# Reworked hand-over from the convolution to the adapter matmul: weight staging for the first slot, the last channel pair, and the order of the first slot's matmuls

A Trainium2 kernel in raw Bass, reviewed for correctness before it was run.

## The reference

~~~python
import numpy as np
import jax
import jax.numpy as jnp
def _softmax(x, axis=-1):
    return jax.nn.softmax(x, axis=axis)
def _gelu(x):
    return jax.nn.gelu(x, approximate=True)
def _silu(x):
    return jax.nn.silu(x)
def _sigmoid(x):
    return jax.nn.sigmoid(x)
def _layernorm(x, axis=-1, eps=1e-05):
    m = jnp.mean(x, axis=axis, keepdims=True)
    v = jnp.var(x, axis=axis, keepdims=True)
    return (x - m) / jnp.sqrt(v + eps)
def _scatter_add(tgt, idx, src, axis=0):
    return tgt.at[idx].add(src)
def _segment_sum(src, seg, n):
    return jax.ops.segment_sum(src, seg, n)
kernel_name = 'mk_cond_resid_d2_seqx_r4_3362b5'
def setup_inputs(seed: int=0):
    np.random.seed(seed)
    _w = jnp.asarray
    def _rec_inputs():
        import jax
        import jax.numpy as jnp
        _rk = jax.random.key(seed)
        x = -0.0003929 + 0.9999 * jax.random.normal(jax.random.fold_in(_rk, 1), (32, 64, 1024), jnp.float32)
        _lenS = 64 - jax.random.randint(jax.random.fold_in(_rk, 7), (32,), 0, max(1, 64 // 4) + 1, jnp.int32)
        _lenS2 = 64 - jax.random.randint(jax.random.fold_in(_rk, 8), (32,), 0, max(1, 64 // 4) + 1, jnp.int32)
        itok_B_8_3872 = jax.random.randint(jax.random.fold_in(_rk, 11), (32,), 8, 3873, jnp.int32)
        itok_B_3_7 = jax.random.randint(jax.random.fold_in(_rk, 12), (32,), 3, 8, jnp.int32)
        return (x, itok_B_8_3872, itok_B_3_7)
    x, itok_B_8_3872, itok_B_3_7 = _rec_inputs()
    def _L0_cond_setup():
        import math
        import jax, jax.numpy as jnp
        import numpy as np
        H, N, B, L = (64, 64, 16, 1024)
        DT_MIN, DT_MAX = (0.001, 0.1)
        def _get_kernel(log_dt, C, log_A_real, A_imag, length):
            Cc = C[..., 0] + 1j * C[..., 1]
            dt = jnp.exp(log_dt)
            A = -jnp.exp(log_A_real) + 1j * A_imag
            dtA = A * dt[:, None]
            P = dtA[:, :, None] * jnp.arange(length, dtype=jnp.float32)
            Cs = Cc * (jnp.exp(dtA) - 1.0) / A
            K = 2.0 * jnp.einsum('hn,hnl->hl', Cs, jnp.exp(P)).real
            return K
        key = jax.random.key(seed)
        ks = jax.random.split(key, 6)
        u = jax.random.normal(ks[0], (B, H, L), dtype=jnp.float32)
        length = jax.random.randint(ks[1], (B,), 0, L)
        log_dt = jax.random.uniform(ks[2], (H,), dtype=jnp.float32) * (math.log(DT_MAX) - math.log(DT_MIN)) + math.log(DT_MIN)
        C = jax.random.normal(ks[3], (H, N, 2), dtype=jnp.float32)
        log_A_real = jnp.log(0.5 * jnp.ones((H, N), dtype=jnp.float32))
        A_imag = math.pi * jnp.broadcast_to(jnp.arange(N, dtype=jnp.float32), (H, N))
        D = jax.random.normal(ks[4], (H,), dtype=jnp.float32)
        return {'u': u, 'length': length, 'log_dt': log_dt, 'C': C, 'log_A_real': log_A_real, 'A_imag': A_imag, 'D': D}
    _L0_cond_all = _L0_cond_setup()
    _L0_cond_in = {k: v for k, v in _L0_cond_all.items() if k in ('log_dt', 'C', 'log_A_real', 'A_imag', 'D')}
    del _L0_cond_all
    def _L1_cond_setup():
        import jax, jax.numpy as jnp
        import numpy as np
        MAX_LORAS, OUT, IN = (8, 1024, 1024)
        B, S = (4, 512)
        key = jax.random.key(seed)
        k1, k2, k3 = jax.random.split(key, 3)
        x = jax.random.normal(k1, (B, S, IN), dtype=jnp.float32)
        weight = jax.random.normal(k2, (MAX_LORAS, OUT, IN), dtype=jnp.float32) * 0.02
        adapter_ids = jax.random.randint(k3, (B,), 0, MAX_LORAS, dtype=jnp.int32)
        return {'x': x, 'weight': weight, 'adapter_ids': adapter_ids}
    _L1_cond_all = _L1_cond_setup()
    _L1_cond_in = {k: v for k, v in _L1_cond_all.items() if k in ('weight',)}
    del _L1_cond_all
    return {'x': x, 'itok_B_8_3872': itok_B_8_3872, 'itok_B_3_7': itok_B_3_7, 'L0_cond_log_dt': _L0_cond_in['log_dt'], 'L0_cond_C': _L0_cond_in['C'], 'L0_cond_log_A_real': _L0_cond_in['log_A_real'], 'L0_cond_A_imag': _L0_cond_in['A_imag'], 'L0_cond_D': _L0_cond_in['D'], 'L1_cond_weight': _L1_cond_in['weight']}
def reference(x, itok_B_8_3872, itok_B_3_7, L0_cond_log_dt, L0_cond_C, L0_cond_log_A_real, L0_cond_A_imag, L0_cond_D, L1_cond_weight):
    import jax
    import jax.numpy as jnp
    def _L0_cond_ref(u, length, log_dt, C, log_A_real, A_imag, D):
        import math
        import jax, jax.numpy as jnp
        import numpy as np
        H, N, B, L = (64, 64, 16, 1024)
        DT_MIN, DT_MAX = (0.001, 0.1)
        def _get_kernel(log_dt, C, log_A_real, A_imag, length):
            Cc = C[..., 0] + 1j * C[..., 1]
            dt = jnp.exp(log_dt)
            A = -jnp.exp(log_A_real) + 1j * A_imag
            dtA = A * dt[:, None]
            P = dtA[:, :, None] * jnp.arange(length, dtype=jnp.float32)
            Cs = Cc * (jnp.exp(dtA) - 1.0) / A
            K = 2.0 * jnp.einsum('hn,hnl->hl', Cs, jnp.exp(P)).real
            return K
        Bq, Hq, Lq = u.shape
        mask = (jnp.arange(Lq) < length[:, None]).astype(u.dtype)
        u_m = u * mask[:, None, :]
        kernel = _get_kernel(log_dt, C, log_A_real, A_imag, Lq)
        n = 2 * Lq
        k_f = jnp.fft.rfft(kernel, n=n)
        u_f = jnp.fft.rfft(u_m, n=n)
        y = jnp.fft.irfft(u_f * k_f, n=n)[..., :Lq]
        y = y + u_m * D[:, None]
        return y * mask[:, None, :]
    def _L1_cond_ref(x, weight, adapter_ids):
        import jax, jax.numpy as jnp
        import numpy as np
        MAX_LORAS, OUT, IN = (8, 1024, 1024)
        B, S = (4, 512)
        w = weight[adapter_ids]
        return jnp.einsum('bsi,boi->bso', x, w)
    x = x + _L0_cond_ref(x, itok_B_8_3872, L0_cond_log_dt, L0_cond_C, L0_cond_log_A_real, L0_cond_A_imag, L0_cond_D)
    x = x + _L1_cond_ref(x, L1_cond_weight, itok_B_3_7)
    return x
_drawn_inputs = setup_inputs
def setup_inputs(seed=0):
    import zlib
    import numpy as np
    out = dict(_drawn_inputs(seed))
    spreads = {'L0_cond_log_A_real': (-0.6931471824645996, 0.2)}
    factors = {}
    for name, (base, spread) in spreads.items():
        noise = np.random.default_rng([zlib.crc32(name.encode()), seed]).standard_normal(out[name].shape)
        drawn = base * np.exp(spread * noise) if base else spread * noise
        out[name] = jnp.asarray(drawn.astype(out[name].dtype))
    for name, factor in factors.items():
        out[name] = (out[name] * factor).astype(out[name].dtype)
    return out
~~~

## The kernel before

This version passed the check below.

Parts that the change does not touch are left out, as marked.

~~~python
import math
from contextlib import ExitStack
import concourse.bass as bass
from concourse import mybir
class Chain:
    def __init__(self, engine, semaphore):
        self.engine, self.semaphore, self.base, self.n = engine, semaphore, 0, 0
    def turn(self, base):
        self.base, self.n = base, 0
    def mark(self, instruction):
        self.n += 1
        instruction.then_inc(self.semaphore, 1)
    def link(self, instruction):
        self.mark(instruction)
        self.engine.wait_ge(self.semaphore, self.base + self.n)
def ssm_conv_then_adapter_kernel(nc, x_in, control_in, params_in, w_in, out):
    f32, f32r, f16, i32 = mybir.dt.float32, mybir.dt.float32r, mybir.dt.float16, mybir.dt.int32
    ALU = mybir.AluOpType
    ACT = mybir.ActivationFunctionType
    AX = mybir.AxisListType.X
    P = 128
    B, H, L = out.shape
    N = P // 2
    NA = w_in.shape[0]
    NB = L // P
    COL = NB * B
    GH = 8
    NG = H // GH
    NPAIR = GH // 2
    S = 32
    KROW = L + P
    COPIES = 32
    RUN = P // COPIES
    Q = 4
    CQ = NB // Q
    SLOTS = (B + NA) // 2
    SURE = B // 2
    POS = 2 * (SLOTS + 1)
    FIELDS = 8
    F_B0, F_B1, F_FIRST, F_ADAPTER, F_TWO, F_ACTIVE, F_NUMBER, F_ODD = range(FIELDS)
    EARLY_QUARTERS = (2, 5)
    WARM_START, WARM_MIDDLE = 26, 12
    PEEL = 4
    HALF = L // 2
    SCALED = 3
    INV_2PI = 1.0 / (2.0 * math.pi)
    TWO_PI_HI = 6.28125
    TWO_PI_LO = 2.0 * math.pi - TWO_PI_HI
    PI_BELOW = 3.141592
    TWO_PI = 2.0 * math.pi
    HALF_BELOW = PI_BELOW / TWO_PI
    LOG2E = 1.0 / math.log(2.0)
    LN2_HI = 0.693359375
    LN2_LO = math.log(2.0) - LN2_HI
    ctx = ExitStack()
    with ctx:
        def sem(name):
            return ctx.enter_context(nc.semaphore(name))
        def tile(where, name, shape, dt=f32):
            return where.enter_context(nc.sbuf_tensor(name, shape, dt))
        z = tile(ctx, "z", [P, H, COL])
        z_group = z[:, :, :].rearrange("p (g h) n -> p g (h n)", g=NG)
        z_pair = z[:, :, :].rearrange("p (k e) n -> p k e n", e=2)
        z_hcb = z[:, :, :].rearrange("p h (c b) -> p c h b", c=NB)
        mask = tile(ctx, "mask", [P, NB, B])
        ident = tile(ctx, "ident", [P, P])
        table = tile(ctx, "table", [1, (SLOTS + 1) * FIELDS], i32)
        with ExitStack() as early:
            tile(early, "lower_quarters_of_w_hi", [P, NB // 2, L])
            w_raw_early = tile(early, "w_raw_early", [P, NB // 2, L])
        w_hi = tile(ctx, "w_hi", [P, NB, L], f32r)
        with ExitStack() as early:
            skip_row = tile(early, "skip_row", [P, GH])
            k_scaled = tile(early, "k_scaled", [S, GH, S])
            ones = tile(early, "ones", [P, P])
            scratch = tile(early, "scratch", [P, 10 * H])
            magnitude = tile(early, "magnitude", [P, NPAIR, 2 * COL])
            tile(early, "rest_of_lower_quarters_of_w_lo", [P, NB // 2 * L - GH * S - GH - P - 10 * H - NPAIR * 2 * COL])
            x16 = tile(early, "x16", [P, 2, 2, GH * COL], f16)
        w_lo = tile(ctx, "w_lo", [P, NB, L], f32r)
        with ExitStack() as early:
            mag = tile(early, "mag", [P, 2, H, S])
            phase = tile(early, "phase", [P, 2, GH, S])
            turns = tile(early, "turns", [P, 2, GH, S], i32)
            sine = tile(early, "sine", [P, 2, GH, S])
            factor = tile(early, "factor", [P, 2, GH, S])
            swapped = tile(early, "swapped", [P, GH, S])
            left = tile(early, "left", [P, GH, S])
            k_tile = tile(early, "k_tile", [S, GH, S, 2], f16)
            ctl = tile(early, "ctl", [P, 1024])
        w_raw = tile(ctx, "w_raw", [P, NB, L])
        def raw(s, q):
            if isinstance(s, int) and s == 0 and q < 2:
                return w_raw_early[:, CQ * (1 - q):CQ * (2 - q), :]
            return w_raw[:, CQ * q:CQ * (q + 1), :]
        with ExitStack() as early:
            strips = tile(early, "strips", [P, NPAIR, 2, L])
            mid = tile(early, "mid", [P, 2, 2, COL])
            small = tile(early, "small", [P, 38 * H])
        strips16 = strips[:, :, :, :].bitcast(f16).rearrange("p k e (d m two) -> p k e two d m", two=2, d=NB)
        z_hi = tile(ctx, "z_hi", [P, 2, NB, P], f32r)
        z_lo = tile(ctx, "z_lo", [P, 2, NB, P], f32r)
        o_tile = tile(ctx, "o_tile", [P, 2, L])
        taken = [0]
        def small_tile(n, dt=f32, parts=P):
            v = small[0:parts, taken[0]:taken[0] + n]
            taken[0] += n
            assert taken[0] <= 38 * H
            return v if dt == f32 else v.bitcast(dt)
        params = small_tile(6 * H)
        exponent = params[:, 0:2 * H]
# ... lines 112 to 148 left out
        at = [0]
        def ctl_tile(n, dt=f32, parts=B):
            v = ctl[0:parts, at[0]:at[0] + n]
            at[0] += n
# ... lines 153 to 174 left out
        banks = [ctx.enter_context(nc.psum_tensor(f"bank{i}", [P, 512], f32)) for i in range(8)]
# ... lines 176 to 180 left out
        k_row = nc.dram_tensor("k_row", [H, KROW], f32, kind="Internal")
        k_rows = k_row[:, P:KROW].rearrange("(g h) (a b) -> g a h b", g=NG, a=S)
        k_dram = nc.dram_tensor("k_padded", [H, COPIES, KROW], f32, kind="Internal")
# ... lines 184 to 189 left out
        consts = sem("consts")
        dve_step, pool_step = sem("dve_step"), sem("pool_step")
        dre_ready = sem("dre_ready")
        e_ready = sem("e_ready")
# ... lines 194 to 196 left out
        coef_ready = sem("coef_ready")
        least_ready, slots_placed = sem("least_ready"), sem("slots_placed")
        table_rows, table_ready = sem("table_rows"), sem("table_ready")
        angle_step = sem("angle_step")
        angle_ready, sine_ready = sem("angle_ready"), sem("sine_ready")
        factor_ready, swap_ready = sem("factor_ready"), sem("swap_ready")
        left_ready = sem("left_ready")
        skip_ready = sem("skip_ready")
# ... lines 205 to 208 left out
        k_made, k_scaled_ready = sem("k_made"), sem("k_scaled_ready")
        k_hi_ready, k_out = sem("k_hi_ready"), sem("k_out")
        k_stored, k_copied = sem("k_stored"), sem("k_copied")
        first_copied = [sem(f"first_copied{k}") for k in range(NPAIR)]
        zeros_ready, zeros_stored = sem("zeros_ready"), sem("zeros_stored")
        strip_in = [[sem(f"strip_in{k}_{e}") for e in range(2)] for k in range(NPAIR)]
        conv_done = sem("conv_done")
        masked = sem("masked")
        added, added_last = sem("added"), sem("added_last")
        early_hi_ready, early_lo_ready = sem("early_hi_ready"), sem("early_lo_ready")
        raw_in = [sem(f"raw_in{q}") for q in range(Q)]
        diag_ready = sem("diag_ready")
        w_hi_ready, w_lo_ready = sem("w_hi_ready"), sem("w_lo_ready")
        w_used = sem("w_used")
        z_hi_ready, z_lo_ready = sem("z_hi_ready"), sem("z_lo_ready")
        out_act, out_dve = sem("out_act"), sem("out_dve")
        stored = [sem("stored0"), sem("stored1")]
        all_stored = sem("all_stored")
        NCONST = 17
        block = ctx.enter_context(nc.Block())
        def field(engine, s, f, top):
            return engine.value_load(table[0:1, bass.ds(s * FIELDS + f, 1)], min_val=0, max_val=top)
        def slot_loop(engine, body):
            for s in range(1, PEEL):
                body(s, s % 2, s // 2)
            with engine.Fori(PEEL // 2, SURE // 2) as t:
                for par in range(2):
                    body(2 * t + par, par, t)
            with engine.Fori(SURE // 2, SLOTS // 2) as t:
                for par in range(2):
                    active = field(engine, 2 * t + par, F_ACTIVE, 1)
                    with engine.If(active == 1):
                        body(2 * t + par, par, t)
        def last_slot(engine, body):
            but_two = engine.value_load(table[0:1, SLOTS * FIELDS + F_NUMBER:SLOTS * FIELDS + F_NUMBER + 1],
                                  min_val=SURE - 2, max_val=SLOTS - 2)
            odd = field(engine, SLOTS, F_ODD, 1)
            with engine.If(odd == 1):
# ... lines 247 to 250 left out
        def _(sp):
# ... lines 252 to 260 left out
            def copy_rows(g):
                sp.wait_ge(k_stored, 16 * (g + 1))
                sp.dma_start(k_dram[g * GH:(g + 1) * GH].rearrange("h q n -> q h n"),
                             k_row[g * GH:(g + 1) * GH].unsqueeze(0).to_broadcast([COPIES, GH, KROW])
                             ).then_inc(k_copied, 16)
            def copy_first_rows(k):
                sp.wait_ge(k_stored, 16)
                sp.dma_start(k_dram[2 * k:2 * k + 2].rearrange("h q n -> q h n"),
                             k_row[2 * k:2 * k + 2].unsqueeze(0).to_broadcast([COPIES, 2, KROW])
                             ).then_inc(first_copied[k], 16)
            def load_strips(g, k):
                if g == 0:
                    sp.wait_ge(first_copied[k], 16)
                else:
                    sp.wait_ge(conv_done, (g - 1) * NPAIR + k + 1)
                for e in range(2):
                    sp.dma_start(strips[:, k, e, :], strip_source(g * GH + 2 * k + e)).then_inc(strip_in[k][e], 16)
            def load_weights(s, adapter, q):
                if not (isinstance(s, int) and s == 0):
                    sp.wait_ge(w_lo_ready, Q * (s - 1) + q + 1)
                sp.dma_start(raw(s, q).rearrange("p c n -> p (c n)"),
                             w_in[bass.ds(adapter, 1), q].rearrange("o p n -> (o p) n")
                             ).then_inc(raw_in[q], 16)
            sp.wait_ge(zeros_stored, 16)
            for k in range(NPAIR):
                copy_first_rows(k)
            for g in range(NG - 1):
                if g > 0:
                    sp.wait_ge(k_copied, 16 * g)
                for k in range(NPAIR):
                    load_strips(g, k)
                    if k == 1:
                        copy_rows(g + 1)
                if g in EARLY_QUARTERS:
                    if g == EARLY_QUARTERS[0]:
                        sp.wait_ge(least_ready, 1)
                        first_adapter = sp.value_load(least_adapter[0:1, 0:1], min_val=0, max_val=NA - 1)
                    load_weights(0, first_adapter, EARLY_QUARTERS.index(g))
            sp.wait_ge(k_copied, 16 * (NG - 1))
            for k in range(NPAIR):
                load_strips(NG - 1, k)
            sp.wait_ge(table_ready, 1)
            for q in (2, 3):
                load_weights(0, first_adapter, q)
            def weights_ahead(s):
                first = field(sp, s, F_FIRST, 1)
                adapter = field(sp, s, F_ADAPTER, NA - 1)
                with sp.If(first == 1):
                    for q in range(Q):
                        load_weights(s, adapter, q)
                with sp.Else():
                    for q in range(Q):
                        sp.wait_ge(raw_in[q], 16 * s)
                        sp.sem_inc(raw_in[q], 16)
            def store_slot(s, par):
# ... lines 316 to 319 left out
                sp.wait_ge(out_dve, s + 1)
                sp.dma_start(out[bass.ds(b0, 1)].rearrange("o h n -> (o h) n"),
                             o_tile[0:H, par, :]).then_inc(stored[par], 16)
                sp.dma_start(out[bass.ds(b1, 1)].rearrange("o h n -> (o h) n"),
                             o_tile[H:P, par, :], cond=two == 1).then_inc(stored[par], 16)
            def slot(s, par, t):
                weights_ahead(s + 1)
                store_slot(s - 1, 1 - par)
# ... lines 328 to 337 left out
        def _(pool):
# ... lines 339 to 371 left out
            PER = 2
            def left_factor(g):
                chain.turn(base + PER * g)
                pool.wait_ge(factor_ready, g + 1)
                if not (isinstance(g, int) and g == 0):
                    pool.wait_ge(k_made, g)
                nc.gpsimd.tensor_copy(skip_row[0:1, :], d_row[0:1, bass.ds(g * GH, GH)]).then_inc(skip_ready, 1)
                chain.link(nc.gpsimd.tensor_tensor(left[:, :, :], factor[:, 0, :, :],
                                                   alpha[:, bass.ds(g * GH, GH)].unsqueeze(2).to_broadcast([P, GH, S]),
                                                   ALU.mult))
                pool.wait_ge(swap_ready, 2 * (g + 1))
                chain.link(nc.gpsimd.tensor_tensor(swapped[:, :, :], swapped[:, :, :],
                                                   beta[:, bass.ds(g * GH, GH)].unsqueeze(2).to_broadcast([P, GH, S]),
                                                   ALU.mult))
                nc.gpsimd.tensor_tensor(left[:, :, :], left[:, :, :], swapped[:, :, :], ALU.add).then_inc(left_ready, 1)
            def add_masked(g, pairs=range(NPAIR)):
                pool.wait_ge(x_loaded, g + 1)
                for k in pairs:
                    n = g * NPAIR + k
                    pool.wait_ge(masked, 2 * (n + 1))
                    nc.gpsimd.tensor_tensor(z_pair[:, bass.ds(n, 1)].rearrange("p o e n -> p (o e n)"),
                                            z_pair[:, bass.ds(n, 1)].rearrange("p o e n -> p (o e n)"),
                                            mid[:, k % 2, :, :].rearrange("p e n -> p (e n)"), ALU.add).then_inc(added, 1)
            left_factor(0)
            left_factor(1)
            left_factor(2)
            add_masked(0, [0, 1])
            with pool.Fori(1, NG - 2) as g:
                left_factor(g + 2)
                add_masked(g - 1, [2, 3])
                add_masked(g, [0, 1])
            add_masked(NG - 3, [2, 3])
            def add_identity(s, quarters=range(Q)):
                for q in quarters:
                    pool.wait_ge(raw_in[q], 16 * (s + 1))
                    for c in range(CQ * q, CQ * (q + 1)):
                        diagonal = raw(s, q)[:, c - CQ * q, c * P:(c + 1) * P]
                        nc.gpsimd.tensor_tensor(diagonal, diagonal,
                                                ident[:, :], ALU.add).then_inc(diag_ready, 1)
            add_masked(NG - 2, [0])
            add_identity(0, [0, 1])
            add_masked(NG - 2, [1, 2, 3])
            add_masked(NG - 1, [0, 1, 2])
            add_identity(0, [2, 3])
            def slot(s):
                first = field(pool, s, F_FIRST, 1)
                with pool.If(first == 1):
                    add_identity(s)
                with pool.Else():
                    pool.wait_ge(diag_ready, NB * s)
                    pool.sem_inc(diag_ready, NB)
            pool.wait_ge(table_ready, 1)
            with pool.Fori(1, SLOTS) as s:
                slot(s)
        @block.scalar
        def _(act):
            def scaled_magnitudes(g):
                for h in range(g * GH, (g + 1) * GH):
                    last = nc.scalar.activation(mag[:, :, h, :], power.rearrange("p (e s) -> p e s", e=2), ACT.Exp,
                                                scale=dre[:, h:h + 1])
                last.then_inc(mag_ready, 1)
            def rest_of_magnitudes():
                act.wait_ge(e_ready, 1)
# ... lines 435 to 441 left out
            def sines(g):
                act.wait_ge(angle_ready, g + 1)
                if not (isinstance(g, int) and g == 0):
                    act.wait_ge(factor_ready, g)
                nc.scalar.activation(sine[:, :, :, :].rearrange("p e h s -> p (e h s)"),
                                     phase[:, :, :, :].rearrange("p e h s -> p (e h s)"),
                                     ACT.Sin, bias=halfpi, scale=TWO_PI).then_inc(sine_ready, 1)
            def exchange(g):
                act.wait_ge(factor_ready, g + 1)
                if not (isinstance(g, int) and g == 0):
                    act.wait_ge(left_ready, g)
# ... lines 453 to 471 left out
            def x_high(g):
# ... lines 473 to 475 left out
                nc.scalar.activation(x16[:, bass.ds(g % 2, 1), 0, :].rearrange("p o n -> p (o n)"),
                                     z_group[:, bass.ds(g, 1), :].rearrange("p o n -> p (o n)"), ACT.Copy,
                                     scale=x_scale[:, bass.ds(g, 1)]).then_inc(x_hi_ready, 1)
            sines(0)
            act.wait_ge(zeros_ready, 1)
# ... lines 481 to 506 left out
            sum_x(3)
            with act.Fori(4, NG) as g:
                sines(g)
                exchange(g)
                x_high(g - 1)
                k_high(g)
                store_k(g)
                sum_x(g)
            x_high(NG - 1)
            def split_high(s, quarters=range(Q)):
                for q in quarters:
                    act.wait_ge(diag_ready, NB * s + CQ * (q + 1))
                    if not (isinstance(s, int) and s == 0):
                        act.wait_ge(w_used, Q * (s - 1) + q + 1)
                    elif q >= 2:
                        act.wait_ge(w_lo_ready, Q - q)
                    cs = slice(CQ * q, CQ * (q + 1))
                    nc.scalar.copy(w_hi[:, cs, :].rearrange("p c n -> p (c n)"),
                                   raw(s, q).rearrange("p c n -> p (c n)")).then_inc(w_hi_ready, 1)
            def high_parts(b, par, channels, done):
                for j in range(2):
                    nc.scalar.copy(z_hi[:, par, :, j * H + channels.start:j * H + channels.stop],
                                   z_hcb[:, :, channels, bass.ds(b[j], 1)].rearrange("p c h o -> p c (h o)")
                                   ).then_inc(done, 1)
            def gather_high(s, par):
                b = [field(act, s, f, B - 1) for f in (F_B0, F_B1)]
                if not (isinstance(s, int) and s < 2):
                    act.wait_ge(w_used, Q * (s - 1))
                high_parts(b, par, slice(0, H), z_hi_ready)
            def finish(s, par, t):
                act.wait_ge(w_used, Q * (s + 1))
                if not (isinstance(t, int) and t == 0):
                    act.wait_ge(stored[par], 32 * t)
                nc.scalar.copy(o_tile[:, par, 0:HALF], slot_ps[par][0][:, :]).then_inc(out_act, 1)
            def slot(s, par, t):
                gather_high(s, par)
                first = field(act, s, F_FIRST, 1)
                with act.If(first == 1):
                    split_high(s)
                with act.Else():
                    act.wait_ge(w_hi_ready, Q * s)
                    act.sem_inc(w_hi_ready, Q)
                finish(s - 1, 1 - par, t - 1 + par)
            def finish_last(m, par):
                act.wait_ge(w_used, Q * (m + 2))
                act.wait_ge(stored[par], 16 * (m + (1 - par)))
                nc.scalar.copy(o_tile[:, par, 0:HALF], slot_ps[par][0][:, :]).then_inc(out_act, 1)
            split_high(0, [0, 1])
            act.wait_ge(table_ready, 1)
            first_slot = [field(act, 0, f, B - 1) for f in (F_B0, F_B1)]
            act.wait_ge(added, (NG - 1) * NPAIR)
            act.wait_ge(conv_done, (NG - 1) * NPAIR + 2)
            high_parts(first_slot, 0, slice(0, H - GH), early_hi_ready)
            act.wait_ge(added, NG * NPAIR - 1)
            act.wait_ge(added_last, 1)
            high_parts(first_slot, 0, slice(H - GH, H), z_hi_ready)
            split_high(0, [2, 3])
            slot_loop(act, slot)
            last_slot(act, finish_last)
        @block.vector
        def _(dve):
            v = nc.vector
            chain = Chain(dve, dve_step)
            link = chain.link
            steps = Chain(dve, angle_step)
            scale_chain = Chain(dve, scale_step)
            def expm1_parts(x, n):
# ... lines 574 to 581 left out
                link(v.tensor_scalar(scale2[:, 0:n], k, 127.0, float(1 << 23), ALU.add, ALU.mult))
            def reduce_angle(r, k, x, limits, last):
                link(v.tensor_scalar(k, x, INV_2PI, None, ALU.mult))
                link(v.scalar_tensor_tensor(x, k, -TWO_PI_HI, x, ALU.mult, ALU.add))
                link(v.scalar_tensor_tensor(r, k, -TWO_PI_LO, x, ALU.mult, ALU.add))
                last(v.tensor_scalar(r, r, *limits, ALU.max, ALU.min))
            v.memset(mid[0:H, 0, 0, 0:P], 0.0).then_inc(zeros_ready, 1)
            dve.wait_ge(params_loaded, 16)
            expm1_parts(exponent, 2 * H)
# ... lines 591 to 610 left out
            def factors(g):
                dve.wait_ge(sine_ready, g + 1)
                dve.wait_ge(mag_ready, min(g, SCALED) + 1 if isinstance(g, int) else SCALED + 1)
                if not (isinstance(g, int) and g == 0):
                    dve.wait_ge(k_made, g)
                v.tensor_tensor(factor[:, :, :, :], sine[:, :, :, :], mag[:, :, bass.ds(g * GH, GH), :],
                                ALU.mult).then_inc(factor_ready, 1)
            def k_scaled_out(g):
                dve.wait_ge(k_made, g + 1)
# ... lines 620 to 643 left out
            def x_low(g):
                dve.wait_ge(x_hi_ready, g + 1)
                buffer = x16[:, bass.ds(g % 2, 1), :, :].rearrange("p o e n -> p (o e) n")
                v.scalar_tensor_tensor(buffer[:, 1, :], z_group[:, bass.ds(g, 1), :].rearrange("p o n -> p (o n)"),
                                       x_scale[:, bass.ds(g, 1)], buffer[:, 0, :],
                                       ALU.mult, ALU.subtract).then_inc(x_lo_ready, 1)
            def mask_pair(g, k):
                n = g * NPAIR + k
                dve.wait_ge(conv_done, n + 1)
# ... lines 653 to 691 left out
            link(v.tensor_tensor(crossed, e_ri, turned, ALU.mult))
            v.tensor_tensor(alpha, product[:, 0:H], product[:, H:2 * H], ALU.subtract).then_inc(coef_ready, 1)
            v.tensor_tensor(beta, crossed[:, 0:H], crossed[:, H:2 * H], ALU.add).then_inc(coef_ready, 1)
            factors(0)
# ... lines 696 to 750 left out
            link(v.tensor_scalar(ids, ids, 0.0, NA - 1.0, ALU.max, ALU.min))
            v.tensor_reduce(least_adapter, ids[0:1, 0:B], AX, ALU.min).then_inc(least_ready, 1)
            with dve.Fori(2, NG - 3) as g:
                turn(g)
# ... lines 755 to 791 left out
            link(v.tensor_copy(out_t[:, F_ACTIVE, :], there[:, 0, :]))
            link(v.tensor_scalar(out_t[:, F_NUMBER, ns - 1:ns], number, -2.0, None, ALU.add))
            link(v.tensor_scalar(out_t[:, F_ODD, ns - 1:ns], number, 0.5, -0.25, ALU.mult, ALU.add))
            link(v.tensor_copy(odd, out_t[:, F_ODD, ns - 1:ns]))
            link(v.scalar_tensor_tensor(out_t[:, F_ODD, ns - 1:ns], odd, -2.0, number, ALU.mult, ALU.add))
            v.memset(table[0:1, 6:7], 0).then_inc(table_ready, 1)
            def split_low(s, q):
                dve.wait_ge(w_hi_ready, Q * s + q + 1)
                cs = slice(CQ * q, CQ * (q + 1))
                v.tensor_tensor(w_lo[:, cs, :], raw(s, q), w_hi[:, cs, :].bitcast(f32),
                                ALU.subtract).then_inc(w_lo_ready, 1)
            def low_parts(b, par, channels, done):
                for j in range(2):
                    v.tensor_tensor(z_lo[:, par, :, j * H + channels.start:j * H + channels.stop],
                                    z_hcb[:, :, channels, bass.ds(b[j], 1)].rearrange("p c h o -> p c (h o)"),
                                    z_hi[:, par, :, j * H + channels.start:j * H + channels.stop].bitcast(f32),
                                    ALU.subtract).then_inc(done, 1)
            def gather_low(s, par):
                b = [field(dve, s, f, B - 1) for f in (F_B0, F_B1)]
                dve.wait_ge(z_hi_ready, 2 * (s + 1))
                low_parts(b, par, slice(0, H), z_lo_ready)
            def finish(s, par, t):
                dve.wait_ge(w_used, Q * (s + 1))
                if not (isinstance(t, int) and t == 0):
                    dve.wait_ge(stored[par], 32 * t)
                v.tensor_copy(o_tile[:, par, HALF:L], slot_ps[par][1][:, :]).then_inc(out_dve, 1)
            def slot(s, par, t):
                gather_low(s, par)
                first = field(dve, s, F_FIRST, 1)
                with dve.If(first == 1):
                    for q in range(Q):
                        split_low(s, q)
                with dve.Else():
                    dve.wait_ge(w_lo_ready, Q * s)
                    dve.sem_inc(w_lo_ready, Q)
                finish(s - 1, 1 - par, t - 1 + par)
            def finish_last(m, par):
                dve.wait_ge(w_used, Q * (m + 2))
                dve.wait_ge(stored[par], 16 * (m + (1 - par)))
                v.tensor_copy(o_tile[:, par, HALF:L], slot_ps[par][1][:, :]).then_inc(out_dve, 1)
            mask_pair(NG - 2, 2)
            split_low(0, 0)
            mask_pair(NG - 2, 3)
            split_low(0, 1)
            mask_pair(NG - 1, 0)
            mask_pair(NG - 1, 1)
            first_slot = [field(dve, 0, f, B - 1) for f in (F_B0, F_B1)]
            dve.wait_ge(early_hi_ready, 2)
            low_parts(first_slot, 0, slice(0, H - GH), early_lo_ready)
            mask_pair(NG - 1, 2)
            mask_pair(NG - 1, NPAIR - 1)
            dve.wait_ge(masked, 2 * NG * NPAIR)
            dve.wait_ge(x_loaded, NG)
            last_pair = z_pair[:, H // 2 - 1, :, :].rearrange("p e n -> p (e n)")
            v.tensor_tensor(last_pair, last_pair, mid[:, (NPAIR - 1) % 2, :, :].rearrange("p e n -> p (e n)"),
                            ALU.add).then_inc(added_last, 1)
            dve.wait_ge(z_hi_ready, 2)
            low_parts(first_slot, 0, slice(H - GH, H), z_lo_ready)
            for q in (2, 3):
                split_low(0, q)
            slot_loop(dve, slot)
            last_slot(dve, finish_last)
        @block.tensor
        def _(pe):
            mm = nc.tensor.matmul
            def k_rows_made(g):
                pe.wait_ge(left_ready, g + 1)
                pe.wait_ge(skip_ready, g + 1)
                if not (isinstance(g, int) and g == 0):
                    pe.wait_ge(k_scaled_ready, g)
                for i in range(GH):
                    mm(k_ps[0:S, i * S:(i + 1) * S], left[:, i, :], factor[:, 1, i, :], start=(i == 0), stop=False)
                last = mm(k_ps[0:S, 0:GH * S].rearrange("a (h b) -> a h b", b=S)[:, :, 0], corner, skip_row[:, :],
                          start=False, stop=True)
                last.then_inc(k_made, 1)
            def convolve(g, k):
                if k == 0:
                    pe.wait_ge(x_lo_ready, g + 1)
                if not (isinstance(g, int) and g == 0):
                    pe.wait_ge(masked, 2 * ((g - 1) * NPAIR + k + 1))
                for e in range(2):
                    pe.wait_ge(strip_in[k][e], 16 * (g + 1))
                    col = (2 * k + e) * COL
                    for d in range(NB):
                        for k_part, x_part in ((0, 0), (0, 1), (1, 0)):
                            last = mm(conv_ps[k][:, e * COL + d * B:(e + 1) * COL], strips16[:, k, e, k_part, d, :],
                                      x16[:, bass.ds(g % 2, 1), x_part, col:col + (NB - d) * B].rearrange("p o n -> p (o n)"),
                                      start=(d == 0 and k_part == x_part), stop=(d == NB - 1 and k_part == 1))
                last.then_inc(conv_done, 1)
            def sum_x_bound(g):
                pe.wait_ge(x_sums_ready, NPAIR * (g + 1))
                if not (isinstance(g, int) and g == 0):
                    pe.wait_ge(x_scale_ready, g)
                mm(x_bound_ps, ones[:, :], x_sums, start=True, stop=True).then_inc(x_bound_summed, 1)
            pe.wait_ge(consts, NCONST + 1)
            sum_x_bound(0)
            pe.wait_ge(bound_ready, 1)
            mm(k_bound_ps, ones[:, :], c_over_a[:, 0:H], start=True, stop=True).then_inc(k_bound_summed, 1)
            k_rows_made(0)
            for _ in range(WARM_START):
                mm(banks[5][:, 0:P], ones[:, :], ones[:, :], start=True, stop=True)
            k_rows_made(1)
            convolve(0, 0)
# ... lines 895 to 899 left out
            sum_x_bound(2)
            with pe.Fori(1, NG - 2) as g:
                convolve(g, 0)
                k_rows_made(g + 2)
# ... lines 904 to 907 left out
            for k in range(3):
                convolve(NG - 2, k)
            pe.wait_ge(slots_placed, 1)
            for f in range(3):
                last = mm(table_ps[0:1, f * POS:(f + 1) * POS], values[:, f:f + 1], match, start=True, stop=True)
            last.then_inc(table_rows, 1)
            convolve(NG - 2, 3)
            for k in range(NPAIR):
                convolve(NG - 1, k)
            def slot(s, par, t):
                pe.wait_ge(z_lo_ready, 2 * (s + 1))
                if not (isinstance(s, int) and s < 2):
                    pe.wait_ge(out_act, s - 1)
                    pe.wait_ge(out_dve, s - 1)
                for q in range(Q):
                    pe.wait_ge(w_lo_ready, Q * s + q + 1)
                    for c in range(CQ * q, CQ * (q + 1)):
                        for left_, right in ((z_hi, w_hi), (z_hi, w_lo), (z_lo, w_hi)):
                            for half in range(2):
                                last = mm(slot_ps[par][half][:, :], left_[:, par, c, :],
                                          right[:, c, half * HALF:(half + 1) * HALF],
                                          start=(c == 0 and left_ is z_hi and right is w_hi),
                                          stop=(c == NB - 1 and left_ is z_lo))
                    last.then_inc(w_used, 1)
            pe.wait_ge(w_hi_ready, 1)
            pe.wait_ge(table_ready, 1)
            for _ in range(WARM_MIDDLE):
                mm(banks[5][:, :], w_hi[:, 0, 0:P], w_hi[:, 0, 0:HALF], start=True, stop=True)
            pe.wait_ge(masked, 2 * NG * NPAIR)
            pe.wait_ge(early_lo_ready, 2)
            slot(0, 0, 0)
            slot_loop(pe, slot)
def kernel(**inputs):
    import numpy as np
    import concourse.bacc as bacc
    from concourse import mybir as mb
    from concourse.bass_utils import run_bass_kernel_spmd
    x = np.asarray(inputs["x"])
    B, H, L = x.shape
    P, GH, Q = 128, 8, 4
    NB = L // P
# ... lines 949 to 952 left out
    NA = w.shape[0]
    arrays = {
        "x": x.reshape(B, H // GH, GH, NB, P).transpose(1, 4, 2, 3, 0).reshape(H // GH, P, GH * NB * B),
        "control": np.concatenate([np.tile(lens, (P, 1)), np.tile(ids, (P, 1)), np.tile(ids, P // B)[:, None]], 1),
        "params": np.concatenate([np.tile(log_dt, (P, 1)), *(np.tile(m.T, (2, 1)) for m in (log_a, a_imag, c[..., 0], c[..., 1])),
                                  np.tile(d, (P, 1))], 1),
        "w": w.reshape(NA, L, Q, NB // Q, P).transpose(0, 2, 4, 3, 1).reshape(NA, Q, P, NB // Q * L),
    }
    arrays = {k: np.ascontiguousarray(v) for k, v in arrays.items()}
    nc = bacc.Bacc("TRN2", target_bir_lowering=False, num_devices=1)
    args = [nc.dram_tensor(f"in_{k}", v.shape, mb.dt.from_np(v.dtype), kind="ExternalInput").ap() for k, v in arrays.items()]
    out = nc.dram_tensor("out", (B, H, L), mb.dt.float32, kind="ExternalOutput").ap()
# ... lines 965 to 967 left out
~~~

## The change

The change drops the separate early weight buffer, so all four weight quarters of slot 0 go into `w_raw` once the magnitudes, control data and convolution kernels there are dead. To shorten the tail after the last convolution, VectorE computes the last channel pair of the first slot directly into a small tile. It splits that tile into `z_hi` and `z_lo` itself, and only afterwards adds the whole last pair into `z`. TensorE gets a `first_slot` that interleaves the high-weight and low-weight products so that it can start as soon as each half-split quarter arrives.

~~~diff
--- before.py
+++ after.py
@@ -37,10 +37,9 @@
     SURE = B // 2
     POS = 2 * (SLOTS + 1)
     FIELDS = 8
     F_B0, F_B1, F_FIRST, F_ADAPTER, F_TWO, F_ACTIVE, F_NUMBER, F_ODD = range(FIELDS)
-    EARLY_QUARTERS = (2, 5)
-    WARM_START, WARM_MIDDLE = 26, 12
+    WARM_START = 26
     PEEL = 4
     HALF = L // 2
     SCALED = 3
     INV_2PI = 1.0 / (2.0 * math.pi)
@@ -64,11 +63,9 @@
         z_hcb = z[:, :, :].rearrange("p h (c b) -> p c h b", c=NB)
         mask = tile(ctx, "mask", [P, NB, B])
         ident = tile(ctx, "ident", [P, P])
         table = tile(ctx, "table", [1, (SLOTS + 1) * FIELDS], i32)
-        with ExitStack() as early:
-            tile(early, "lower_quarters_of_w_hi", [P, NB // 2, L])
-            w_raw_early = tile(early, "w_raw_early", [P, NB // 2, L])
+        last_pair_first_slot = tile(ctx, "last_pair_first_slot", [P, 2, NB, 2])
         w_hi = tile(ctx, "w_hi", [P, NB, L], f32r)
         with ExitStack() as early:
             skip_row = tile(early, "skip_row", [P, GH])
             k_scaled = tile(early, "k_scaled", [S, GH, S])
@@ -88,11 +85,9 @@
             left = tile(early, "left", [P, GH, S])
             k_tile = tile(early, "k_tile", [S, GH, S, 2], f16)
             ctl = tile(early, "ctl", [P, 1024])
         w_raw = tile(ctx, "w_raw", [P, NB, L])
-        def raw(s, q):
-            if isinstance(s, int) and s == 0 and q < 2:
-                return w_raw_early[:, CQ * (1 - q):CQ * (2 - q), :]
+        def raw(q):
             return w_raw[:, CQ * q:CQ * (q + 1), :]
         with ExitStack() as early:
             strips = tile(early, "strips", [P, NPAIR, 2, L])
             mid = tile(early, "mid", [P, 2, 2, COL])
@@ -214,8 +209,9 @@
         strip_in = [[sem(f"strip_in{k}_{e}") for e in range(2)] for k in range(NPAIR)]
         conv_done = sem("conv_done")
         masked = sem("masked")
         added, added_last = sem("added"), sem("added_last")
+        last_hi_ready, last_lo_ready = sem("last_hi_ready"), sem("last_lo_ready")
         early_hi_ready, early_lo_ready = sem("early_hi_ready"), sem("early_lo_ready")
         raw_in = [sem(f"raw_in{q}") for q in range(Q)]
         diag_ready = sem("diag_ready")
         w_hi_ready, w_lo_ready = sem("w_hi_ready"), sem("w_lo_ready")
@@ -277,9 +273,9 @@
                     sp.dma_start(strips[:, k, e, :], strip_source(g * GH + 2 * k + e)).then_inc(strip_in[k][e], 16)
             def load_weights(s, adapter, q):
                 if not (isinstance(s, int) and s == 0):
                     sp.wait_ge(w_lo_ready, Q * (s - 1) + q + 1)
-                sp.dma_start(raw(s, q).rearrange("p c n -> p (c n)"),
+                sp.dma_start(raw(q).rearrange("p c n -> p (c n)"),
                              w_in[bass.ds(adapter, 1), q].rearrange("o p n -> (o p) n")
                              ).then_inc(raw_in[q], 16)
             sp.wait_ge(zeros_stored, 16)
             for k in range(NPAIR):
@@ -290,18 +286,16 @@
                 for k in range(NPAIR):
                     load_strips(g, k)
                     if k == 1:
                         copy_rows(g + 1)
-                if g in EARLY_QUARTERS:
-                    if g == EARLY_QUARTERS[0]:
-                        sp.wait_ge(least_ready, 1)
-                        first_adapter = sp.value_load(least_adapter[0:1, 0:1], min_val=0, max_val=NA - 1)
-                    load_weights(0, first_adapter, EARLY_QUARTERS.index(g))
             sp.wait_ge(k_copied, 16 * (NG - 1))
             for k in range(NPAIR):
                 load_strips(NG - 1, k)
+            sp.wait_ge(least_ready, 1)
+            first_adapter = sp.value_load(least_adapter[0:1, 0:1], min_val=0, max_val=NA - 1)
+            sp.wait_ge(factor_ready, NG)
             sp.wait_ge(table_ready, 1)
-            for q in (2, 3):
+            for q in range(Q):
                 load_weights(0, first_adapter, q)
             def weights_ahead(s):
                 first = field(sp, s, F_FIRST, 1)
                 adapter = field(sp, s, F_ADAPTER, NA - 1)
@@ -404,16 +398,14 @@
             def add_identity(s, quarters=range(Q)):
                 for q in quarters:
                     pool.wait_ge(raw_in[q], 16 * (s + 1))
                     for c in range(CQ * q, CQ * (q + 1)):
-                        diagonal = raw(s, q)[:, c - CQ * q, c * P:(c + 1) * P]
+                        diagonal = raw(q)[:, c - CQ * q, c * P:(c + 1) * P]
                         nc.gpsimd.tensor_tensor(diagonal, diagonal,
                                                 ident[:, :], ALU.add).then_inc(diag_ready, 1)
-            add_masked(NG - 2, [0])
-            add_identity(0, [0, 1])
-            add_masked(NG - 2, [1, 2, 3])
+            add_masked(NG - 2)
             add_masked(NG - 1, [0, 1, 2])
-            add_identity(0, [2, 3])
+            add_identity(0)
             def slot(s):
                 first = field(pool, s, F_FIRST, 1)
                 with pool.If(first == 1):
                     add_identity(s)
@@ -517,13 +509,11 @@
                 for q in quarters:
                     act.wait_ge(diag_ready, NB * s + CQ * (q + 1))
                     if not (isinstance(s, int) and s == 0):
                         act.wait_ge(w_used, Q * (s - 1) + q + 1)
-                    elif q >= 2:
-                        act.wait_ge(w_lo_ready, Q - q)
                     cs = slice(CQ * q, CQ * (q + 1))
                     nc.scalar.copy(w_hi[:, cs, :].rearrange("p c n -> p (c n)"),
-                                   raw(s, q).rearrange("p c n -> p (c n)")).then_inc(w_hi_ready, 1)
+                                   raw(q).rearrange("p c n -> p (c n)")).then_inc(w_hi_ready, 1)
             def high_parts(b, par, channels, done):
                 for j in range(2):
                     nc.scalar.copy(z_hi[:, par, :, j * H + channels.start:j * H + channels.stop],
                                    z_hcb[:, :, channels, bass.ds(b[j], 1)].rearrange("p c h o -> p c (h o)")
@@ -550,18 +540,16 @@
             def finish_last(m, par):
                 act.wait_ge(w_used, Q * (m + 2))
                 act.wait_ge(stored[par], 16 * (m + (1 - par)))
                 nc.scalar.copy(o_tile[:, par, 0:HALF], slot_ps[par][0][:, :]).then_inc(out_act, 1)
-            split_high(0, [0, 1])
             act.wait_ge(table_ready, 1)
             first_slot = [field(act, 0, f, B - 1) for f in (F_B0, F_B1)]
             act.wait_ge(added, (NG - 1) * NPAIR)
             act.wait_ge(conv_done, (NG - 1) * NPAIR + 2)
             high_parts(first_slot, 0, slice(0, H - GH), early_hi_ready)
             act.wait_ge(added, NG * NPAIR - 1)
-            act.wait_ge(added_last, 1)
-            high_parts(first_slot, 0, slice(H - GH, H), z_hi_ready)
-            split_high(0, [2, 3])
+            high_parts(first_slot, 0, slice(H - GH, H - 2), z_hi_ready)
+            split_high(0)
             slot_loop(act, slot)
             last_slot(act, finish_last)
         @block.vector
         def _(dve):
@@ -797,9 +785,9 @@
             v.memset(table[0:1, 6:7], 0).then_inc(table_ready, 1)
             def split_low(s, q):
                 dve.wait_ge(w_hi_ready, Q * s + q + 1)
                 cs = slice(CQ * q, CQ * (q + 1))
-                v.tensor_tensor(w_lo[:, cs, :], raw(s, q), w_hi[:, cs, :].bitcast(f32),
+                v.tensor_tensor(w_lo[:, cs, :], raw(q), w_hi[:, cs, :].bitcast(f32),
                                 ALU.subtract).then_inc(w_lo_ready, 1)
             def low_parts(b, par, channels, done):
                 for j in range(2):
                     v.tensor_tensor(z_lo[:, par, :, j * H + channels.start:j * H + channels.stop],
@@ -829,26 +817,37 @@
                 dve.wait_ge(w_used, Q * (m + 2))
                 dve.wait_ge(stored[par], 16 * (m + (1 - par)))
                 v.tensor_copy(o_tile[:, par, HALF:L], slot_ps[par][1][:, :]).then_inc(out_dve, 1)
             mask_pair(NG - 2, 2)
-            split_low(0, 0)
             mask_pair(NG - 2, 3)
-            split_low(0, 1)
             mask_pair(NG - 1, 0)
             mask_pair(NG - 1, 1)
             first_slot = [field(dve, 0, f, B - 1) for f in (F_B0, F_B1)]
             dve.wait_ge(early_hi_ready, 2)
+            mask_pair(NG - 1, 2)
             low_parts(first_slot, 0, slice(0, H - GH), early_lo_ready)
-            mask_pair(NG - 1, 2)
+            dve.wait_ge(z_hi_ready, 2)
+            low_parts(first_slot, 0, slice(H - GH, H - 2), z_lo_ready)
             mask_pair(NG - 1, NPAIR - 1)
             dve.wait_ge(masked, 2 * NG * NPAIR)
             dve.wait_ge(x_loaded, NG)
+            last_mid = mid[:, (NPAIR - 1) % 2, :, :]
+            for j in range(2):
+                chain.mark(v.tensor_tensor(last_pair_first_slot[:, j, :, :].unsqueeze(3),
+                                           z_hcb[:, :, H - 2:H, bass.ds(first_slot[j], 1)],
+                                           last_mid.rearrange("p e (c b) -> p c e b", c=NB)[:, :, :, bass.ds(first_slot[j], 1)],
+                                           ALU.add))
+            dve.wait_ge(dve_step, chain.n)
+            def last_pair_of(part):
+                return part[:, 0, :, :].rearrange("p c (j h) -> p j c h", j=2)[:, :, :, H - 2:H]
+            v.tensor_copy(last_pair_of(z_hi), last_pair_first_slot[:, :, :, :]).then_inc(last_hi_ready, 1)
+            dve.wait_ge(last_hi_ready, 1)
+            v.tensor_tensor(last_pair_of(z_lo), last_pair_first_slot[:, :, :, :], last_pair_of(z_hi).bitcast(f32),
+                            ALU.subtract).then_inc(last_lo_ready, 1)
             last_pair = z_pair[:, H // 2 - 1, :, :].rearrange("p e n -> p (e n)")
-            v.tensor_tensor(last_pair, last_pair, mid[:, (NPAIR - 1) % 2, :, :].rearrange("p e n -> p (e n)"),
+            v.tensor_tensor(last_pair, last_pair, last_mid.rearrange("p e n -> p (e n)"),
                             ALU.add).then_inc(added_last, 1)
-            dve.wait_ge(z_hi_ready, 2)
-            low_parts(first_slot, 0, slice(H - GH, H), z_lo_ready)
-            for q in (2, 3):
+            for q in range(Q):
                 split_low(0, q)
             slot_loop(dve, slot)
             last_slot(dve, finish_last)
         @block.tensor
@@ -913,8 +912,31 @@
             last.then_inc(table_rows, 1)
             convolve(NG - 2, 3)
             for k in range(NPAIR):
                 convolve(NG - 1, k)
+            def first_slot():
+                def products(q, parts, start=False, stop=False):
+                    for c in range(CQ * q, CQ * (q + 1)):
+                        for left_, right in parts:
+                            for half in range(2):
+                                last = mm(slot_ps[0][half][:, :], left_[:, 0, c, :], right[:, c, half * HALF:(half + 1) * HALF],
+                                          start=(start and c == CQ * q and left_ is z_hi),
+                                          stop=(stop and c == CQ * (q + 1) - 1))
+                    return last
+                def with_high(q, start=False):
+                    pe.wait_ge(w_hi_ready, q + 1)
+                    products(q, ((z_hi, w_hi), (z_lo, w_hi)), start=start)
+                def with_low(q, stop=False):
+                    pe.wait_ge(w_lo_ready, q + 1)
+                    products(q, ((z_hi, w_lo),), stop=stop).then_inc(w_used, 1)
+                with_high(0, start=True)
+                with_high(1)
+                with_low(0)
+                with_high(2)
+                with_low(1)
+                with_high(3)
+                with_low(2)
+                with_low(3, stop=True)
             def slot(s, par, t):
                 pe.wait_ge(z_lo_ready, 2 * (s + 1))
                 if not (isinstance(s, int) and s < 2):
                     pe.wait_ge(out_act, s - 1)
@@ -928,15 +950,14 @@
                                           right[:, c, half * HALF:(half + 1) * HALF],
                                           start=(c == 0 and left_ is z_hi and right is w_hi),
                                           stop=(c == NB - 1 and left_ is z_lo))
                     last.then_inc(w_used, 1)
-            pe.wait_ge(w_hi_ready, 1)
             pe.wait_ge(table_ready, 1)
-            for _ in range(WARM_MIDDLE):
-                mm(banks[5][:, :], w_hi[:, 0, 0:P], w_hi[:, 0, 0:HALF], start=True, stop=True)
             pe.wait_ge(masked, 2 * NG * NPAIR)
             pe.wait_ge(early_lo_ready, 2)
-            slot(0, 0, 0)
+            pe.wait_ge(z_lo_ready, 2)
+            pe.wait_ge(last_lo_ready, 1)
+            first_slot()
             slot_loop(pe, slot)
 def kernel(**inputs):
     import numpy as np
     import concourse.bacc as bacc
~~~

## The check

The check is the build for the chip, then a run in the instruction-level simulator with its race detector on. The run must end, and the outputs must be finite and agree with the reference within bounds. The ways it can end:

A. it passes
B. a data race: two accesses to the same memory (SBUF, PSUM or DRAM) that nothing orders, a PSUM bank conflict among them
C. a semaphore race: a wait that different increments can meet, or an increment or clear that is not ordered with a wait and can change what the wait sees
D. deadlock or hang: instructions wait on each other for ever, whether the build finds the cycle, the simulator stops, or the run times out
E. NaN or inf turns up in an output or on the way
F. wrong values: finite, but they differ from the reference by more than the check allows
G. a read of memory that was never written or still holds another tile's data, or an access out of bounds
H. the build refuses the kernel: no space, an operand or instruction that the hardware rules do not allow, or a check of the builder such as low-precision accumulation
I. the chip stops the program with an error

## The review, before the run

**`z`, channels 62 and 63 (least trusted).** VectorE writes them for all batches in `v.tensor_tensor(last_pair, last_pair, ...).then_inc(added_last, 1)`. ScalarE used to execute `act.wait_ge(added_last, 1)` before its last gather. That line is gone, and no shown code waits on `added_last` any more.

Slot 0 no longer needs the wait. Its last pair comes from `last_pair_first_slot`, and ScalarE copies only `slice(H - GH, H - 2)`, covered by `added >= 31`.

Slot 1 still reads `z` for every channel. `slot_loop` calls `slot(1, 1, 0)`, whose `gather_high` runs `high_parts(b, par, slice(0, H), z_hi_ready)`. The `w_used` wait there is skipped for `s < 2`.

ScalarE's waits before that read give no order:
- `table_ready` is raised by VectorE before its last `mask_pair` calls, and `added >= 28` and `added >= 31` cover Pool's pairs only, up to index 30.
- `conv_done >= 30` comes from TensorE.
- `diag_ready` up to 8 leads back through Pool and `raw_in` to SP. SP waited on `conv_done <= 28`, `k_copied`, `least_ready`, `factor_ready` and `table_ready`.

All of these can be met before the add. The removed `elif q >= 2: act.wait_ge(w_lo_ready, Q - q)` was another VectorE-to-ScalarE edge. `w_used`, which would carry the order through `w_lo_ready`, is waited on only after this gather.

VectorE's `gather_low(1)` also reads these bytes and waits only for ScalarE's `z_hi_ready`. In time the add probably finishes first, because ScalarE spends several microseconds in `split_high(0)`, so values may be right. No semaphore orders the write and the read.

**`w_raw`, quarters 0 and 1, over `mag`.** The last reader is `factors(NG - 1)`. `sp.wait_ge(factor_ready, NG)` covers it, and ScalarE's writes through `mag_ready`. Safe.

**`w_raw`, quarters 2 and 3.** They overlay phase, factor, left, `k_tile` and ctl, behind the same `k_copied` and `table_ready` waits as before. Safe.

**`w_hi`.** It no longer overlays an early tile, so the first split needs no extra wait. `w_lo` is written after VectorE has seen every `conv_done`, so `x16` and `ones` are dead.

**`z_hi` and `z_lo`, parity 0.** ScalarE writes channels 0–61 of `z_hi`, and VectorE channels 62–63 and all of `z_lo`. VectorE waits `z_hi_ready >= 2`, then its own `last_hi_ready`. TensorE waits `early_lo_ready`, `z_lo_ready` and `last_lo_ready`. Strips pairs 0 and 1 underneath are finished by `conv_done`. Safe.

**`last_pair_first_slot`.** Two marked adds are followed by `dve.wait_ge(dve_step, chain.n)`. This is right if this chain's base stays 0; the loops appear to use the other chains. The reads of `z` finish before the full add overwrites it.

**Counts.** `z_hi_ready` and `z_lo_ready` still gain 2 for slot 0. `w_used` gains 4. `with_low(q)` always follows `with_high(q)`, so `w_used >= q + 1` frees both weight halves of that quarter.

**PSUM.** `start` is set only at c = 0 on z_hi × w_hi, once per bank. `stop` comes on the last product. All three product types cover all eight chunks.

**Deadlock.** `mask_pair(NG - 1, 2)` now precedes the `z_hi_ready` wait, so Pool can reach `added = 31` and ScalarE can proceed. No cycle found.

**Space and shapes.** Counting the visible tiles gives 212640 + 128 = 212768 bytes per partition, under the limit of about 212,800. New operands have at most three free dimensions and matching extents. The f32r rounding residue is kept in `z_lo`.

Chances: A 13%, B 77%, C 2%, D 2%, E 1%, F 2%, G 1%, H 2%, I 0%.

Forecast: B.

## The result

The version failed with a data race.

~~~text
RaceCondition: Single-core race (core 0)
READ(z) without proper synchronization with prior op WRITE(z) which is DVE instruction #287, but this READ is only synchronized with DVE instructions through #276.
Prior Instruction I-3387 : DVE TensorTensor out=[dt.float32@z_set+15872:[[16384, 128], [1, 512]]] in=[dt.float32@z_set+15872:[[16384, 128], [1, 512]], dt.float32@mid_set+512:[[1024, 128], [1, 512]]] op=AluOpType.add  update:S[added_last]++1
Current Instruction I-1975 : ACT TensorCopy out=[dt.float32r@z_hi_set+1024:[[2048, 128], [128, 8], [1, 64]]] in=[dt.float32@z_set:R[Activation_tmp_1978][[16384, 128], [32, 8], [256, 64]]]  update:S[z_hi_ready]++1
~~~

## The repair

A later version passed the same check. Against the failing version:

~~~diff
--- before.py
+++ after.py
@@ -543,18 +543,19 @@
                 nc.scalar.copy(o_tile[:, par, 0:HALF], slot_ps[par][0][:, :]).then_inc(out_act, 1)
             act.wait_ge(table_ready, 1)
             first_slot = [field(act, 0, f, B - 1) for f in (F_B0, F_B1)]
             act.wait_ge(added, (NG - 1) * NPAIR)
             act.wait_ge(conv_done, (NG - 1) * NPAIR + 2)
             high_parts(first_slot, 0, slice(0, H - GH), early_hi_ready)
             act.wait_ge(added, NG * NPAIR - 1)
             high_parts(first_slot, 0, slice(H - GH, H - 2), z_hi_ready)
             split_high(0)
+            act.wait_ge(added_last, 1)
             slot_loop(act, slot)
             last_slot(act, finish_last)
         @block.vector
         def _(dve):
             v = nc.vector
             chain = Chain(dve, dve_step)
             link = chain.link
             steps = Chain(dve, angle_step)
             scale_chain = Chain(dve, scale_step)
~~~

## Why

**The fault.** VectorE adds the last convolution pair into `z` for all batches with `v.tensor_tensor(last_pair, last_pair, last_mid...).then_inc(added_last, 1)`. The only shown wait on that semaphore, ScalarE's `act.wait_ge(added_last, 1)`, was deleted. Slot 0 no longer needs it: ScalarE gathers only `slice(H - GH, H - 2)`, and VectorE supplies channels 62 and 63 through `last_pair_first_slot`. The deleted line also protected every later reader of `z` on ScalarE.

**The two accesses.** `COL` is 8 × 32 = 256, so `z_set+15872` is channel 62, and 512 elements cover channels 62 and 63. The read writes `z_hi_set+1024`. One parity of `z_hi` is 8 × 128 = 1024 elements, so this is parity 1, j = 0, and `[256, 64]` walks all 64 channels of `z`. That is `high_parts(b, par, slice(0, H), z_hi_ready)` inside `gather_high` for an odd slot.

**Which slot.** Slot 1 is the only odd slot left unordered. Before slot 2, ScalarE runs `finish(0)`, which waits for `w_used >= 4`. TensorE gives that only after `w_lo_ready`, and VectorE's `split_low(0, q)` comes after the add. In slot 1 the `w_used` wait is skipped by `if not (isinstance(s, int) and s < 2)`.

**The numbers in the message.** ScalarE's strongest link to VectorE before that read is `added >= 31`. Pool's add of pair 30 waits for `masked >= 62`, the end of `mask_pair(NG - 1, 2)`. After it VectorE issues:
- 2 + 2 instructions in `low_parts`;
- 2 in the last `mask_pair`, as `masked` counts two per pair;
- two marked adds;
- the copy;
- the subtraction;
- the full add.

That makes eleven, and 276 + 11 = 287. The body of `mask_pair` is left out, so its two instructions are inferred from the counts. The sum fits exactly.

**The repair.** It is one line: `act.wait_ge(added_last, 1)` between `split_high(0)` and `slot_loop(act, slot)`. `added_last` is incremented once, on completion of the full add, so no ScalarE gather from slot 1 on can precede it. This cures the race; it does not merely silence the check.

`gather_low(1)` on VectorE is also behind the wait, through `z_hi_ready`. The wait can form no cycle. VectorE's last needs from ScalarE before the add are `early_hi_ready` and `z_hi_ready >= 2`, both incremented earlier in ScalarE's order, as are the ones it waits for before them, such as `x_hi_ready`. ScalarE's weight splits for slot 0 stay ahead of the wait, so they are not held back by the add.

**What is unrelated.** The new weight staging, the `first_slot` matmul order, the small tile and the semaphores `last_hi_ready` and `last_lo_ready` are unchanged in the version that passed. The deleted `elif q >= 2: act.wait_ge(w_lo_ready, Q - q)` is a different case. In the old code it did not order this pair: it asked for at most two low splits, which the old VectorE code ran before its final add. In the new VectorE order `split_low(0, 0)` and `split_low(0, 1)` follow the full add, so by the code this wait, had it stayed in `split_high(0)`, would have put slot 1's gather behind the add.

**What is not settled.** The detector reports a missing order. It calls the write the prior operation, so it does not show a read ahead of the add in the simulated run, and no output values are given.

## On a chip

It could do harm: the architecture overview in the Trainium skill says the engines run independently and that unsynchronised access to the same memory is a real hazard, so ScalarE could read channels 62 and 63 of slot 1 before the convolution is added. By the code, `z_lo` is later formed from the updated `z` minus that stale `z_hi`, so the likely damage is lost precision in those two output rows of slot 1's batches, from the absent low × low product and the rounding of a large `z_lo`. ScalarE's four weight splits come before the read and make the bad order unlikely in time; nothing shown measures this on a chip.

## The review in hindsight

The forecast was right in letter and place. The deciding step was to follow the deleted wait past the reader that the change had rewritten: "Slot 1 still reads `z` for every channel." The review then checked each ScalarE wait that could stand in for it, with counts (`added >= 31`, `conv_done >= 30`, SP's `conv_done <= 28`), and found none that reached the full add. The tool message names the same write and read.

The remark that the removed `act.wait_ge(w_lo_ready, Q - q)` was "another VectorE-to-ScalarE edge" is right but stops short. It required at most `w_lo_ready >= 2`, met by `split_low(0, 0)` and `split_low(0, 1)`. The old VectorE code ran those before the add, so there the edge did not order this pair. The new code runs them after the add, so there the edge would have ordered it.

## What to carry to other kernels

When a change removes a wait because one reader no longer needs the data, list every later access on that engine, and on engines ordered through it, that the wait also covered, and find for each the semaphore that now orders it. Peeled first trips deserve the closest look, because conditions such as `s < 2` skip the waits that order the later trips. If work must overlap the write, move the wait down to just before the next real reader instead of deleting it, as the version that passed does.
